# Attention phase: engine choice for the Q/K projection evacuations, and the pacing of rotary, normalisation and projection fill work

A Trainium2 kernel in raw Bass for eight cores, reviewed for correctness before it was run.

## The reference

~~~python
import numpy as np
import jax
import jax.numpy as jnp
def _softmax(x, axis=-1):
    return jax.nn.softmax(x, axis=axis)
def _gelu(x):
    return jax.nn.gelu(x, approximate=True)
def _silu(x):
    return jax.nn.silu(x)
def _sigmoid(x):
    return jax.nn.sigmoid(x)
def _layernorm(x, axis=-1, eps=1e-5):
    m = jnp.mean(x, axis=axis, keepdims=True)
    v = jnp.var(x, axis=axis, keepdims=True)
    return (x - m) / jnp.sqrt(v + eps)
def _scatter_add(tgt, idx, src, axis=0):
    return tgt.at[idx].add(src)
def _segment_sum(src, seg, n):
    return jax.ops.segment_sum(src, seg, n)
kernel_name = 'mk_seq_postln_d1_jaxref_1024_76fb9e'
def setup_inputs(seed: int = 0):
    np.random.seed(seed)
    _w = jnp.asarray
    def _L0_attn_setup():
        import jax, jax.numpy as jnp
        import numpy as np
        N_HEADS = 16
        ROPE_BASE = 10000.0
        def _rope_tables(seq_len, d_head, dtype):
            inv_freq = 1.0 / ROPE_BASE ** (jnp.arange(0, d_head, 2, dtype=jnp.float32) / d_head)
            t = jnp.arange(seq_len, dtype=jnp.float32)
            freqs = t[:, None] * inv_freq[None, :]
            return (jnp.cos(freqs).astype(dtype), jnp.sin(freqs).astype(dtype))
        def _apply_rope(x, cos, sin):
            half = x.shape[-1] // 2
            x1, x2 = (x[..., :half], x[..., half:])
            return jnp.concatenate([x1 * cos - x2 * sin, x2 * cos + x1 * sin], axis=-1)
        key = jax.random.key(seed)
        k1, k2, k3 = jax.random.split(key, 3)
        d_model = 1024
        x = jax.random.normal(k1, (2, 2048, d_model), dtype=jnp.float32)
        w_qkv = jax.random.normal(k2, (d_model, 3 * d_model), dtype=jnp.float32) * d_model ** (-0.5)
        w_out = jax.random.normal(k3, (d_model, d_model), dtype=jnp.float32) * d_model ** (-0.5)
        return {'x': x, 'w_qkv': w_qkv, 'w_out': w_out}
    _L0_attn_in = _L0_attn_setup()
    def _L0_ffn_setup():
        import jax, jax.numpy as jnp
        import numpy as np
        HIDDEN = 1024
        INNER = 4096
        def _weight_quant(w):
            scale = 1.0 / jnp.clip(jnp.mean(jnp.abs(w)), 1e-05)
            wq = jnp.clip(jnp.round(w * scale), -1.0, 1.0) / scale
            return w + jax.lax.stop_gradient(wq - w)
        def _act_quant(x):
            scale = 127.0 / jnp.clip(jnp.max(jnp.abs(x), axis=-1, keepdims=True), 1e-05)
            xq = jnp.clip(jnp.round(x * scale), -128.0, 127.0) / scale
            return x + jax.lax.stop_gradient(xq - x)
        def _bitlinear(x, w):
            return jnp.einsum('bsi,oi->bso', _act_quant(x), _weight_quant(w))
        key = jax.random.key(seed)
        k0, k1, k2, k3 = jax.random.split(key, 4)
        x = jax.random.normal(k0, (4, 2048, HIDDEN), dtype=jnp.float32)
        w_gate = jax.random.normal(k1, (INNER, HIDDEN), dtype=jnp.float32) / np.sqrt(HIDDEN)
        w_up = jax.random.normal(k2, (INNER, HIDDEN), dtype=jnp.float32) / np.sqrt(HIDDEN)
        w_down = jax.random.normal(k3, (HIDDEN, INNER), dtype=jnp.float32) / np.sqrt(INNER)
        return {'x': x, 'w_gate': w_gate, 'w_up': w_up, 'w_down': w_down}
    _L0_ffn_in = _L0_ffn_setup()
    _d = {
        "L0_attn_x": _L0_attn_in["x"],
        "L0_attn_w_qkv": _L0_attn_in["w_qkv"],
        "L0_attn_w_out": _L0_attn_in["w_out"],
        "L0_ffn_w_gate": _L0_ffn_in["w_gate"],
        "L0_ffn_w_up": _L0_ffn_in["w_up"],
        "L0_ffn_w_down": _L0_ffn_in["w_down"],
    }
    _x0 = _d["L0_attn_x"]
    _d["L0_attn_x"] = jax.random.normal(jax.random.fold_in(jax.random.key(seed), 1), (8, 2048, 1024), dtype=_x0.dtype)
    del _x0
    return _d
def reference(L0_attn_x, L0_attn_w_qkv, L0_attn_w_out, L0_ffn_w_gate, L0_ffn_w_up, L0_ffn_w_down):
    def _L0_attn_ref(x, w_qkv, w_out):
        import jax, jax.numpy as jnp
        import numpy as np
        N_HEADS = 16
        ROPE_BASE = 10000.0
        def _rope_tables(seq_len, d_head, dtype):
            inv_freq = 1.0 / ROPE_BASE ** (jnp.arange(0, d_head, 2, dtype=jnp.float32) / d_head)
            t = jnp.arange(seq_len, dtype=jnp.float32)
            freqs = t[:, None] * inv_freq[None, :]
            return (jnp.cos(freqs).astype(dtype), jnp.sin(freqs).astype(dtype))
        def _apply_rope(x, cos, sin):
            half = x.shape[-1] // 2
            x1, x2 = (x[..., :half], x[..., half:])
            return jnp.concatenate([x1 * cos - x2 * sin, x2 * cos + x1 * sin], axis=-1)
        B, S, D = x.shape
        H = N_HEADS
        dh = D // H
        scale = dh ** (-0.5)
        qkv = x @ w_qkv
        q, k, v = jnp.split(qkv, 3, axis=-1)
        def to_heads(t):
            return t.reshape(B, S, H, dh).transpose(0, 2, 1, 3)
        q, k, v = (to_heads(q), to_heads(k), to_heads(v))
        cos, sin = _rope_tables(S, dh, x.dtype)
        q = _apply_rope(q, cos, sin)
        k = _apply_rope(k, cos, sin)
        scores = jnp.einsum('bhqd,bhkd->bhqk', q, k) * scale
        causal = jnp.tril(jnp.ones((S, S), dtype=bool))
        scores = jnp.where(causal, scores, jnp.finfo(scores.dtype).min)
        attn = jax.nn.softmax(scores, axis=-1)
        out = jnp.einsum('bhqk,bhkd->bhqd', attn, v)
        out = out.transpose(0, 2, 1, 3).reshape(B, S, D)
        return out @ w_out
    def _L0_ffn_ref(x, w_gate, w_up, w_down):
        import jax, jax.numpy as jnp
        import numpy as np
        HIDDEN = 1024
        INNER = 4096
        def _weight_quant(w):
            scale = 1.0 / jnp.clip(jnp.mean(jnp.abs(w)), 1e-05)
            wq = jnp.clip(jnp.round(w * scale), -1.0, 1.0) / scale
            return w + jax.lax.stop_gradient(wq - w)
        def _act_quant(x):
            scale = 127.0 / jnp.clip(jnp.max(jnp.abs(x), axis=-1, keepdims=True), 1e-05)
            xq = jnp.clip(jnp.round(x * scale), -128.0, 127.0) / scale
            return x + jax.lax.stop_gradient(xq - x)
        def _bitlinear(x, w):
            return jnp.einsum('bsi,oi->bso', _act_quant(x), _weight_quant(w))
        gate = jax.nn.silu(_bitlinear(x, w_gate))
        up = _bitlinear(x, w_up)
        return _bitlinear(gate * up, w_down)
    x = L0_attn_x
    x = _layernorm(x + _L0_attn_ref(x, L0_attn_w_qkv, L0_attn_w_out), axis=-1)
    x = _layernorm(x + _L0_ffn_ref(x, L0_ffn_w_gate, L0_ffn_w_up, L0_ffn_w_down), axis=-1)
    return x
~~~

## The kernel before

This version passed the check below.

Parts that the change does not touch are left out, as marked.

~~~python
import contextlib
import numpy as np
import ml_dtypes
import concourse.bass as bass
import concourse.mybir as mybir
from concourse.bass_utils import run_bass_kernel_spmd
F32 = mybir.dt.float32
F16 = mybir.dt.float16
BF16 = mybir.dt.bfloat16
FP8 = mybir.dt.float8e4
AF = mybir.ActivationFunctionType
ALU = mybir.AluOpType
AXX = mybir.AxisListType.X
S = 2048
D = 1024
H = 16
DH = 64
NP = 8
INNER = 4096
NT = 16
NW = INNER * D
CSTAB = 25.0
UN = 2048
INV2PI = float(np.float32(1.0 / (2.0 * np.pi)))
TPI_HI = float(np.float32(2.0 * np.pi))
TPI_LO = float(np.float32(2.0 * np.pi - np.float64(np.float32(2.0 * np.pi))))
PI_CL = float(np.nextafter(np.float32(np.pi), np.float32(0.0)))
# ... lines 28 to 30 left out
CONST_VALS = [0.0, -CSTAB, 1e-5, RND16, -RND16]
NCST = 16
SB0 = 16512
SBEND = 229368
class Lane:
# ... lines 36 to 41 left out
    def need(self, after):
        want = []
        for tok in after:
            if tok is None:
                continue
            sem, val = tok
            if self.seen.get(sem.name, 0) >= val:
                continue
            self.seen[sem.name] = val
            want = [w for w in want if w[0].name != sem.name] + [tok]
        return want
    def do(self, fn, *after):
# ... lines 54 to 81 left out
class Slot:
    def __init__(self, sem):
        self.sem = sem
        self.n = 0
    def tok(self):
        return (self.sem, self.n)
def build_program():
    nc = bass.Bass("TRN2", target_bir_lowering=False)
    d_x = nc.dram_tensor("x", [S, D], F32, kind="ExternalInput").ap()
    d_xu = nc.dram_tensor("xu", [8, 128, UN], F32, kind="ExternalInput").ap()
    d_wqk = nc.dram_tensor("wqk", [8, 128, UN], F32, kind="ExternalInput").ap()
    d_wv = nc.dram_tensor("wv", [4, 128, UN], F32, kind="ExternalInput").ap()
    d_wo = nc.dram_tensor("wo", [4, 128, UN], F32, kind="ExternalInput").ap()
    d_wg = nc.dram_tensor("wg", [16, 128, UN], F32, kind="ExternalInput").ap()
    d_wu = nc.dram_tensor("wu", [16, 128, UN], F32, kind="ExternalInput").ap()
    d_wd = nc.dram_tensor("wd", [16, 128, UN], F32, kind="ExternalInput").ap()
    d_cst = nc.dram_tensor("cst", [128, NCST], F32, kind="ExternalInput").ap()
    d_pos = nc.dram_tensor("pos", [128, 512], F32, kind="ExternalInput").ap()
    d_ones = nc.dram_tensor("ones", [128, 128], F32, kind="ExternalInput").ap()
    d_out = nc.dram_tensor("out", [S, D], F32, kind="ExternalOutput").ap()
    d_tern = [nc.dram_tensor(f"tern{m}", [128, 16 * UN], FP8, kind="Internal").ap()
              for m in range(2)]
    d_aor = nc.dram_tensor("aor", [NP, 128, S], BF16, kind="Internal").ap()
    d_hq = nc.dram_tensor("hqs", [NT, 128, INNER], F16, kind="Internal").ap()
    d_y1 = nc.dram_tensor("y1s", [NT, 128, D], F32, kind="Internal").ap()
    d_tab = nc.dram_tensor("tab", [3, 32, S], BF16, kind="Internal").ap()
    es = contextlib.ExitStack()
    with es:
        def sem(name):
            return es.enter_context(nc.semaphore(name))
        pe = Lane(sem("pe"), False)
        act = Lane(sem("act"), True)
        dve = Lane(sem("dve"), True)
        pool = Lane(sem("pool"), True)
# ... lines 116 to 131 left out
        K = 1024
# ... lines 133 to 141 left out
        O = 2208
# ... lines 143 to 154 left out
        V = at("V", o_V, [128, NT, H * DH], BF16)
        QK = [[at("QK", o_QK + (2 * b + w) * 4 * K, [128, S], BF16) for w in range(2)] for b in range(3)]
        cosT = at("cosT", o_cs, [128, S], BF16)
        sinT = at("sinT", o_cs + 4 * K, [128, S], BF16)
        E = [at("E", o_E + i * 2 * K, [128, 2, 512], BF16) for i in range(5)]
# ... lines 160 to 167 left out
        NR = 7
# ... lines 169 to 171 left out
        TG = at("TG", o_xT, [128, 8, 4096], FP8)
        TD = at("TD", o_V, [128, 32, 1024], FP8)
        TU = at("TU", o_ring, [128, 8, 4096], FP8)
# ... lines 175 to 191 left out
        def banks(name, n=1):
            return es.enter_context(nc.psum_tensor(name, [128, n * 512], F32))[:]
        SC = [banks(f"sc_{i}", 2) for i in range(2)]
        AV = [banks(f"av_{i}") for i in range(2)]
        SU = banks("su")
        PJ = banks("pj")
        G = [SC[0][:, i * 512:(i + 1) * 512] for i in range(2)]
        U = [SC[1][:, i * 512:(i + 1) * 512] for i in range(2)]
        DN = AV
        OP = PJ
# ... lines 202 to 221 left out
        NK = 4
# ... lines 223 to 261 left out
        a4 = dve.do(lambda e: e.tensor_scalar(tb[4], tb[3], -RND32, 0.0, ALU.add, ALU.add), a3)
        a5 = dve.do(lambda e: e.scalar_tensor_tensor(tb[5], tb[4], -TPI_HI, tb[2], ALU.mult, ALU.add), a4)
        a6 = dve.do(lambda e: e.scalar_tensor_tensor(tb[6], tb[4], -TPI_LO, tb[5], ALU.mult, ALU.add), a5)
        a7 = dve.do(lambda e: e.tensor_scalar(tb[7], tb[6], PI_CL, -PI_CL, ALU.min, ALU.max), a6)
        b1 = act.do(lambda e: e.activation(tbb[0], tb[7], AF.Sin), a7)
        b2 = act.do(lambda e: e.activation(tbb[1], tb[7], AF.Sin, scale=-1.0), a7)
        b3 = act.do(lambda e: e.activation(tb[1], tb[7], AF.Sin, scale=0.5), a7)
        a8 = dve.do(lambda e: e.tensor_tensor(tb[3], tb[1], tb[1], ALU.mult), b3)
        a9 = dve.do(lambda e: e.tensor_scalar(tbb[2], tb[3], -2.0, 1.0, ALU.mult, ALU.add), a8)
        s_t = slots("tb", 2)
        for k, tk in ((1, b2), (0, b1), (2, a9)):
            for q in range(4):
                pool.dma(s_t[0], d_tab[k][:, q * 512:(q + 1) * 512],
                         tbb[k][q * 32:(q + 1) * 32, :], tk)
        tt = s_t[0].tok()
        for b in range(4):
            pool.dma(s_t[1], cosT[b * 32:(b + 1) * 32, :], d_tab[2], tt)
            pool.dma(s_t[1], sinT[b * 32:(b + 1) * 32, :], d_tab[0 if b % 2 else 1], tt)
        t_tab = s_t[1].tok()
        t_tabw = s_t[0].tok()
        t_onb = pool.do(lambda e: e.memset(onesb, 1.0))
        alt = {"n": 0}
        def cast(dst, i, tk, *after):
            srcap = ring[i]
            if len(dst.shape) == 3:
                srcap = srcap.rearrange("p (a b) -> p a b", a=dst.shape[1])
            alt["n"] += 1
            if alt["n"] > 7 or (alt["n"] > 2 and alt["n"] % 2 == 1):
                t = dve.do(lambda e: e.tensor_copy(dst, srcap), tk, *after)
            else:
                t = act.do(lambda e: e.activation(dst, srcap, AF.Copy), tk, *after)
            free[i] = t
            top_up(i)
            return t
        wqk_free = [None, None]
        t_wqk = {}
        t_x = {}
        t_wv = []
        nx = 0
        nv = 0
        for kd in kinds:
            i, tk = take()
            if kd == "qk":
                t_wqk[0] = cast(wqk[0], i, tk)
            elif kd == "x":
                nb, hf = nx // 2, nx % 2
                nx += 1
                t_x[(nb, hf)] = cast(xT[:, hf * 4:hf * 4 + 4, nb * 512:(nb + 1) * 512], i, tk)
            else:
                n, hf = nv // 2, nv % 2
                t_wv.append(cast(wv[:, hf * 4:hf * 4 + 4, n * 512:(n + 1) * 512], i, tk))
                nv += 1
        pj_free = {"pj": None, "su": None}
        s_sw = slots("sw", 2)
        swp_free = [None] * 2
        qk_free = [None] * 3
        t_rope = {}
        fill = []
        def proj_group(c, w, nb, bk="pj"):
            B = PJ if bk == "pj" else SU
            out = []
            for kc in range(8):
                def one(kc=kc):
                    toks = []
                    if kc == 0:
                        while c not in t_wqk:
                            bg_item()
                        toks = [t_wqk[c], t_x[(nb, 0)], t_x[(nb, 1)], pj_free[bk]]
                    cuts = ((0, 128),) if c == 0 else ((0, 64), (64, 128))
                    for a, z in cuts:
                        fn = lambda e, a=a, z=z: e.matmul(
                            B[a:z, :], wqk[c % 2][:, kc, w * 128 + a:w * 128 + z],
                            xT[:, kc, nb * 512:(nb + 1) * 512], start=(kc == 0), stop=(kc == 7))
                        if kc == 7 and z == 128:
                            t = pe.do(fn)
                        else:
                            pe.quiet(fn, *toks)
                    if kc < 7:
                        return
                    dst = QK[c % 3][w][:, nb * 512:(nb + 1) * 512]
                    t2 = act.do(lambda e: e.activation(dst, B, AF.Copy), t, qk_free[c % 3])
                    pj_free[bk] = t2
                    if w == 0 and nb == 3:
                        wqk_free[c % 2] = t
                    if nb == 3:
                        rope(c, w, t2)
                out.append(one)
            return out
        def rope(c, w, t2):
            X, W = QK[c % 3][w], swp[w]
            def swap(bs):
                for b in bs:
                    o = b ^ 1
                    pool.dma(s_sw[w], W[b * 32:(b + 1) * 32, :], X[o * 32:(o + 1) * 32, :], t2, swp_free[w])
                if bs[0]:
                    later(11 if c else 5, lambda: finish(s_sw[w].tok()))
            def finish(ts):
                r1 = dve.do(lambda e: e.tensor_tensor(W, W, sinT, ALU.mult), ts, t_tab)
                r2 = dve.do(lambda e: e.tensor_tensor(X, X, cosT, ALU.mult))
                r3 = dve.do(lambda e: e.tensor_tensor(X, X, W, ALU.add), r1, r2)
                swp_free[w] = r3
                t_rope[(c, w)] = r3
            later(1 if c == 0 else 2, lambda: swap((0, 1)))
            later(1 if c == 0 else 3, lambda: swap((2, 3)))
        clock = {"n": 0}
        todo = []
        def later(n, fn):
            todo.append((clock["n"] + n, fn))
        def tick():
            clock["n"] += 1
            due = [f for d, f in todo if d <= clock["n"]]
            todo[:] = [(d, f) for d, f in todo if d > clock["n"]]
            for f in due:
                f()
        def flush():
            while todo:
                tick()
        def pair_proj(c):
            out = []
            for w in (1, 0):
                for nb in range(4):
                    out += proj_group(c, w, nb)
            return out
        t_part = [None] * 3
        thr_due = []
        def run_thr():
            while thr_due:
                m = thr_due.pop(0)
                if t_thr[m] is None:
                    thresholds(m)
        hold = {}
        t_wo = []
        t_thr = [None] * 3
        f8n = {"n": 0}
        s_f8 = slots("f8", 4)
        f8tok = [None] * 4
        cmp_free = [None, None]
        t_tern = [[], [], []]
        t_wvdone = {}
        def bg_item():
            u = seq.pop(0)
            i, tk = hold.pop((u[1], u[2])) if kept(u) else take()
            if u[0] == "qk":
                c = u[1]
                t_wqk[c] = dve.do(lambda e: e.tensor_copy(wqk[c % 2],
                                  ring[i].rearrange("p (a b) -> p a b", a=8)), tk, wqk_free[c % 2])
                free[i] = t_wqk[c]
                later(2, lambda: top_up(i))
                return
            kind, m, n = u
            if kind == "A":
                t = dve.do(lambda e: e.tensor_reduce(part[:, m, n:n + 1], ring[i], AXX, ALU.add,
                                                     apply_absolute_value=True), tk)
                t_part[m] = t
                if n >= 16 - NK and m < 2:
                    hold[(m, n)] = (i, t)
                else:
                    free[i] = t
                    later(2, lambda: top_up(i))
                if n == 15:
                    later(3, lambda: thr_due.append(m))
                return
            while t_thr[m] is None:
                if len(fill) % 8 == 0:
                    if m not in thr_due:
                        thr_due.append(m)
                    run_thr()
                else:
                    fill.pop(0)()
            k = f8n["n"] % 2
            k4 = f8n["n"] % 4
            f8n["n"] += 1
            rs = wsc[:, m * 4:m * 4 + 1]
            t1 = dve.do(lambda e: e.tensor_scalar(cmp_[k], ring[i], rs, F8_STEP, ALU.mult, ALU.min, saturate=False),
                        tk, t_thr[m], cmp_free[k], t_wvdone["t"])
            t2 = dve.do(lambda e: e.tensor_scalar(f8o[k4], cmp_[k], -F8_STEP, 1.0 / F8_STEP,
                                                  ALU.max, ALU.mult, saturate=False),
                        t1, f8tok[k4])
            cmp_free[k] = t2
            free[i] = t2
            slot = s_f8[k4]
            f8tok[k4] = (slot.sem, slot.n + 16)
            t_tern[m].append(f8tok[k4])
            def store():
                sp.dma(slot, d_tern[m][:, n * UN:(n + 1) * UN], f8o[k4], t2)
                top_up(i)
            later(2, store)
        def thresholds(m):
            a = dve.do(lambda e: e.tensor_reduce(tiny[:, m:m + 1], part[:, m, :], AXX, ALU.add), t_part[m])
# ... lines 451 to 454 left out
            pj_free["pj"] = t1
            t2 = dve.do(lambda e: e.reciprocal(tiny[:, 8 + m:9 + m], me), t1)
            t_thr[m] = dve.do(lambda e: e.tensor_scalar(wsc[:, m * 4:m * 4 + 1], tiny[:, 8 + m:9 + m], F8_STEP, None,
                                                        ALU.mult), t2)
        VB = [SC[i // 2][:, (i % 2) * 512:(i % 2 + 1) * 512] for i in range(4)]
        vb_free = [None] * 4
# ... lines 461 to 463 left out
        for nb in range(4):
# ... lines 465 to 468 left out
            for hf in range(2):
                for tq in range(4 * nb, 4 * nb + 4):
                    b = vn % 4
                    vn += 1
                    for kc in range(8):
# ... lines 474 to 481 left out
                        else:
                            t = pe.do(fn)
                    dst = V[:, tq, hf * 512:(hf + 1) * 512]
                    sv = VB[b]
                    vb_free[b] = act.do(lambda e, dst=dst, sv=sv: e.activation(dst, sv, AF.Copy), t)
                    t_V[(tq, hf)] = vb_free[b]
                    if nb >= 1:
# ... lines 489 to 494 left out
        SC = [t.rearrange("p (a b) -> p a b", a=2) for t in SC]
        LAG = 3
        NE = 5
        steps = [(c, j, kc) for c in range(NP) for j in range(4) for kc in range(4 * j + 3)]
        def parts_of(s):
            c, j, kc = steps[s]
# ... lines 501 to 513 left out
        ao_tok = {}
        nfill = 0.0
        for c in range(1, NP):
            fill += pair_proj(c)
        bgdone = 0.0
        bgrate = len(seq) / float(nstep - 52)
        blk = {"n": 0}
        t_lastsc = None
        def scores(s):
            c, j, kc = steps[s]
            Q, Kt = QK[c % 3]
            out = SC[s % 2]
            toks = [t_rope[(c, 0)], t_rope[(c, 1)], t_exp.get(s - 2)]
            if s < 2:
                toks += [vb_free[2 * s], vb_free[2 * s + 1]]
            ps = parts_of(s)
            for k, lo, at_ in ps:
                for hh in range(2):
                    p0 = hh * 64
                    fn = lambda e, p0=p0, hh=hh, k=k, lo=lo, at_=at_: e.matmul(
                        out[:, hh, at_:at_ + 512 - lo], Kt[p0:p0 + 64, k * 128:(k + 1) * 128],
                        Q[p0:p0 + 64, j * 512 + lo:(j + 1) * 512], start=True, stop=True)
                    if hh == 1 and k == ps[-1][0]:
                        t = pe.do(fn)
                    else:
                        pe.quiet(fn, *toks)
                        toks = []
            Et = E[s % NE]
            more = [t_av.get(s - NE)]
            if s < NE:
                more += [t_tabw]
            a, z = ps[0][2], ps[-1][2] + 512 - ps[-1][1]
            t2 = act.do(lambda e: e.activation(Et[:, :, a:z], out[:, :, a:z], AF.Exp,
                                               bias=c_(4), scale=0.125), t, *more)
            t_exp[s] = t2
            if len(ps) == 2:
                tri = Et.rearrange("p a (b q) -> p a b q", q=256)[:, :, :, 0:128]
                t2 = pool.do(lambda e: e.affine_select(tri, tri, [[0, 2], [0, 2], [1, 128]], ALU.is_ge, 0.0,
                                                       base=0, channel_multiplier=-1), t2)
            elif kc >= 4 * j:
                tri = Et[:, :, a:a + 128]
                t2 = pool.do(lambda e: e.affine_select(tri, tri, [[0, 2], [1, 128]], ALU.is_ge, 0.0,
                                                       base=0, channel_multiplier=-1), t2)
            t_E[s] = t2
            return t
        def attend(s):
            c, j, kc = steps[s]
            n = 4 * c + j
            sp_ = kc == 4 * j + 2
            todo_ = [(0, s)] if kc == 0 else [(0, s), (1, s - 1), (1, s)] if kc == 1 else [(0, s), (1, s)]
            for what, q in todo_:
                ps = parts_of(q)
                for k, lo, at_ in ps:
                    for hh in range(2):
                        dst = (AV[n % 2], SU)[what][hh * 64:(hh + 1) * 64, lo:512]
                        w = (V[:, k, (2 * c + hh) * 64:(2 * c + hh + 1) * 64], onesb)[what]
                        end = sp_ and q == s and k == ps[-1][0]
                        fn = lambda e, hh=hh, w=w, dst=dst, q=q, k=k, lo=lo, at_=at_, end=end: e.matmul(
                            dst, w, E[q % NE][:, hh, at_:at_ + 512 - lo], start=k == 0, stop=end)
                        toks = []
                        if what == 0 and hh == 0:
                            toks = [t_E[s], t_V[(k, c // 4)], t_onb]
                            if k == 0:
                                toks += [av_free[n % 2]]
                        if what == 1 and hh == 0 and k == 0:
                            toks = [su_free]
                        if what == 1 and hh == 1 and k == ps[-1][0]:
                            t_av[q] = pe.do(fn)
                        else:
                            pe.quiet(fn, *toks)
            if sp_:
                finish_block(c, j, n, t_av[s])
        def finish_block(c, j, n, t):
            nonlocal su_free
            p = n % 2
            more = [t_tabw] if n < 2 else []
            e1 = act.do(lambda e: e.activation(Lb[p], SU, AF.Ln), t, *more)
            su_free = e1
            e2 = act.do(lambda e: e.activation(Rb[p], Lb[p], AF.Exp, scale=-1.0), e1, r_free[p])
            def norm():
                o = ao[p]
                n2 = dve.do(lambda e: e.tensor_tensor(o, AV[p], Rb[p], ALU.mult), e2, ao_last[p], *more)
                r_free[p] = n2
                av_free[p] = n2
                def store():
                    ao_tok[(c, j)] = ao_last[p] = sp.dma(s_ao[p], d_aor[c][:, j * 512:(j + 1) * 512], o, n2)
                later(2, store)
            later(4 if c < NP - 1 else 2, norm)
        s_w = slots("w2", 8)
        t_w = [[None] * 4, [None] * 4]
        def load_w(m, dst, cells, q, *after):
            n = cells // 4
            t_w[m][q] = sp.dma(s_w[4 * m + q], dst[:, n * q:n * (q + 1), :],
                                 d_tern[m][:, q * 8192:(q + 1) * 8192].rearrange(
                                     "p (a b) -> p a b", a=n), *after, *t_tern[m])
        s_in = slots("in", 4)
        s_out = slots("ot", 2)
        aot_free = [None, None]
        xt_free = [None, None]
        t_in = {}
        def load_tile(t):
            p = t % 2
            a = sp.dma(s_in[p], aot[p], d_aor.rearrange("c p s -> p c s")[:, :, t * 128:(t + 1) * 128],
                      aot_free[p], *[ao_tok[(c, t // 4)] for c in range(NP)])
            b = sp.dma(s_in[2 + p], xt[p], d_x[t * 128:(t + 1) * 128, :], xt_free[p])
            t_in[t] = (a, b)
        op_free = None
        s_xr = Slot(sem("xr"))
        s_hr = slots("hr", 4)
        xraw_free = [None]
        hraw_free = [None] * 4
        t_xraw = {}
        t_hraw = {}
        g_free = [None, None]
        u_free = [None, None]
        dn_free = [None, None]
        sg_free = [None, None]
        h_free = [None] * 8
        hq_free = [None] * 8
        xq_free = None
        xqT_free = [None, None]
        y1_free = [[], []]
        yr_free = [None, None]
        s_y1 = slots("y1", 2)
        s_yr = slots("yr", 2)
        s_hs = slots("hs", 4)
        t_y1s = {}
        t_yr = {}
        t_hs_ = {}
        LAGD = 4
        gmean, umean, dmean = wsc[:, 2:3], wsc[:, 6:7], wsc[:, 10:11]
        def col(t, i):
            k = (t % 5) * 36 + i
            return st[:, k:k + 1]
        def cols(t, i, n):
            k = (t % 5) * 36 + i
            return st[:, k:k + n]
        tk1 = {}
        t_y1 = {}
        t_xq = {}
        t_xqT = {}
        t_hq = {}
        t_hqT = {}
        t_h2 = {}
        t_hqs = {}
        bank_free = {}
        def cols2(t, i, n):
            k = (t % 2) * 20 + i
            return st2[:, k:k + n]
        t_stat = {}
        t_dn = {}
        t_hs = {}
        def outproj(t, hf, cs=range(8)):
            nonlocal op_free
            p = t % 2
            y = y1[p]
            for c in cs:
                fn = lambda e, c=c: e.matmul(OP, aot[p][:, c, :], wo[:, c, hf * 512:(hf + 1) * 512],
                                             start=(c == 0), stop=(c == 7))
                if c == 0:
                    pe.quiet(fn, t_in[t][0], *t_wo, op_free)
                elif c < 7:
                    pe.quiet(fn)
                else:
                    tm = pe.do(fn)
            if cs[-1] < 7:
                return
            a = dve.do(lambda e: e.tensor_tensor(y[:, hf * 512:(hf + 1) * 512], OP,
# ... lines 682 to 691 left out
        def norm1(t, mode):
            y = y1[t % 2]
            def rstd():
                if mode == "early":
                    a = act.do(lambda e: e.activation(col(t, 14), col(t, 13), AF.Ln, bias=c_(5)), tk1[t])
                    return act.do(lambda e: e.activation(col(t, 15), col(t, 14), AF.Exp, scale=-0.5), a)
                a = act.do(lambda e: e.activation(col(t, 14), col(t, 13), AF.Sqrt, bias=c_(5)), tk1[t])
                return dve.do(lambda e: e.reciprocal(col(t, 15), col(t, 14)), a)
            def scale(b):
# ... lines 701 to 709 left out
            def quant(g):
                t_xq[t] = act.do(lambda e: e.activation(xq[0], y, AF.Identity, bias=c_(6), scale=col(t, 18)),
                                 g, xq_free)
                y1_free[t % 2] = [t_y1s[t], t_xq[t]]
                xturn(t)
            if mode == "early":
                later(1, lambda: done.append(scale(rstd())))
                later(5, lambda: quant(done.pop(0)))
            elif mode == "apart":
                done.append(rstd())
# ... lines 720 to 733 left out
        def gateup(t, n):
            b = n % 2
            x_ = xqT[t % 2]
            for dst, W, wt in ((G[b], TG, t_w[0][n // 2]), (U[b], TU, t_w[1][n // 2])):
                fr = g_free[b] if dst is G[b] else u_free[b]
                for kc in range(8):
                    fn = lambda e, kc=kc, dst=dst, W=W: e.matmul(
                        dst, x_[:, kc, :], W[:, n, kc * 512:(kc + 1) * 512],
                        start=(kc == 0), stop=(kc == 7))
                    if kc == 0:
# ... lines 744 to 748 left out
                if W is TG:
                    a = act.do(lambda e: e.activation(sg[b], G[b], AF.Silu, scale=col(t, 19)),
                               tm, t_hs[t], sg_free[b])
                    g_free[b] = a
# ... lines 753 to 761 left out
        def hquant(t, gs=range(4)):
# ... lines 763 to 771 left out
            for g in gs:
                for n in (2 * g, 2 * g + 1):
                    t_hq[n] = act.do(lambda e, n=n: e.activation(hq[:, n, :], h[:, n, :], AF.Identity,
                                                                 bias=c_(6), scale=col(t, 32)),
                                     t_hqs[t], hq_free[n])
# ... lines 777 to 817 left out
        def evac(t, banks_, tm):
            y = yr[t % 2]
            o = y2[0]
            for hf in range(2):
                sl = slice(hf * 512, (hf + 1) * 512)
                a = dve.do(lambda e, sl=sl, hf=hf: e.scalar_tensor_tensor(
                    o[:, sl], banks_[hf], dsc[:, t:t + 1], y[:, sl], ALU.mult, ALU.add),
                    tm[hf], t_yr[t], s_out[0].tok())
                bank_free[id(banks_[hf])] = a
                b = dve.do(lambda e, sl=sl, hf=hf: e.bn_stats(cols2(t, 6 * hf, 6), o[:, sl]), a)
            yr_free[t % 2] = a
            t_stat[t] = dve.do(lambda e: e.bn_aggr(cols2(t, 12, 2), cols2(t, 0, 12)), b)
        def norm2(t):
            o = y2[0]
            a = act.do(lambda e: e.activation(cols2(t, 14, 1), cols2(t, 13, 1), AF.Sqrt, bias=c_(5)), t_stat[t])
            b = dve.do(lambda e: e.reciprocal(cols2(t, 15, 1), cols2(t, 14, 1)), a)
            for hf in range(2):
# ... lines 835 to 842 left out
        t_td = {}
        t_op = {}
        def dload(i):
            t_ds[i] = sp.dma(s_ds[i % 2], dstg[i % 2], d_wd[i], ds_free[i % 2])
        def dunit(i, step):
            k = i % 2
            if step == 0:
                rs = wsc[:, 8:9]
                t_op[i] = dve.do(lambda e: e.tensor_scalar(dcmp[k], dstg[k], rs, F8_STEP, ALU.mult, ALU.min,
                                                           saturate=False), t_ds[i], t_thr[2], dcmp_free[k])
                ds_free[k] = t_op[i]
                if i + 2 < 16:
                    dload(i + 2)
            else:
                o = TD[:, 2 * i:2 * i + 2, :].rearrange("p a b -> p (a b)")
                t_td[i] = dcmp_free[k] = dve.do(lambda e: e.tensor_scalar(o, dcmp[k], -F8_STEP, 1.0 / F8_STEP,
                                                                          ALU.max, ALU.mult, saturate=False),
                                                t_op[i], end1[0])
        stage = {"tg": 0, "tu": 0, "wo": 0, "in": 0}
        wo_in = []
        def tu(q):
            load_w(1, TU, 8, q, free[q])
        def put_wo(q):
            i, tk = wo_in[q]
            t_wo.append(dve.do(lambda e: e.tensor_copy(wo[:, 2 * q:2 * q + 2, :],
                                                       ring[i].rearrange("p (a b) -> p a b", a=2)),
                               tk, *wqk_free, *swp_free))
            free[i] = t_wo[-1]
            if i < 4:
                tu(i)
        def last_pair(s):
            nonlocal op_free, xq_free
            if not stage["tg"] and not fill:
                stage["tg"] = 1
                for q in range(4):
                    later(1 + 4 * q, lambda q=q: load_w(0, TG, 8, q, wqk_free[(NP - 1) % 2]))
            if not stage["tu"] and not seq and t_thr[2] is not None:
                stage["tu"] = 1
                wo_in.extend(take() for q in range(4))
                held = [i for i, tk in wo_in]
                for n, q in enumerate(q for q in range(4) if q not in held):
                    later(2 + 3 * n, lambda q=q: tu(q))
            if stage["tu"] and not stage["wo"] and all((NP - 1, w) in t_rope for w in range(2)):
                stage["wo"] = 1
                for q in range(4):
                    later(1 + q, lambda q=q: put_wo(q))
            if stage["wo"] and not stage["in"] and len(t_wo) == 4 and (NP - 1, 0) in ao_tok:
                stage["in"] = 1
                xt_free[:] = [free[4], free[5]]
                aot_free[:] = [free[4], free[5]]
                xq_free = free[4]
                xraw_free[0] = free[5]
                ds_free[0] = free[6]
                y1_free[:] = [[cmp_free[0]], [cmp_free[1]]]
                yr_free[:] = [None, None]
                op_free = pj_free["pj"]
                load_tile(0)
                load_tile(1)
                n = 7
                for t in range(2):
                    for hf in range(2):
                        for a in range(2):
                            later(n, lambda t=t, hf=hf, a=a: outproj(t, hf, range(4 * a, 4 * a + 4)))
                            n += 1
                    if t == 0:
                        later(n, lambda: norm1(0, "early"))
                later(n + 5, lambda: xtrans(0))
                later(n + 5, lambda: norm1(1, "early"))
        skip = -1
        for s in range(nstep + LAG):
            if s < nstep:
                c, j, kc = steps[s]
                if j == 0 and kc == 0:
                    while not all((c, w) in t_rope for w in range(2)):
                        if fill and len(fill) > 64 * (NP - 1 - c):
                            fill.pop(0)()
                        tick()
                    if c > 0:
                        qk_free[(c - 1) % 3] = t_lastsc
                t_lastsc = scores(s)
                nfill += 2.7 if c == 0 else 1.78
                while fill and nfill >= 1:
                    if s == skip:
                        break
                    nfill -= 1
                    fill.pop(0)()
                    if len(fill) % 8 == 0:
                        skip = s + 1
                        break
                if len(fill) % 8 == 0:
                    run_thr()
            if s >= LAG:
                attend(s - LAG)
            tick()
            if c >= NP - 2:
                last_pair(s)
            bgdone += bgrate
            while seq and bgdone >= 1:
                bgdone -= 1
                bg_item()
        end1 = [(pe.sem, pe.n), (act.sem, act.n)]
        flush()
        assert 0 in t_xqT and 1 in t_xq
        ds_free[1] = r_free[1]
        g_free[:] = [t_exp[nstep - 2]] * 2
        u_free[:] = [t_exp[nstep - 1]] * 2
        bank_free[id(DN[0])], bank_free[id(DN[1])] = av_free
        dload(0)
        dload(1)
        for t in range(NT + LAGD):
            td = t - LAGD
            if t < NT:
                if t + 2 < NT:
                    outproj(t + 2, 0)
                if t == LAGD - 1:
                    pass
                if td >= 0:
                    yload(td)
                for n in range(8):
                    if 0 < t <= LAGD and n in (1, 2, 3):
                        hquant(t - 1, [n])
                    gateup(t, n)
                    if parts and n < 2:
                        parts.pop(0)()
                    if t < LAGD:
                        dunit(4 * t + n // 2, n % 2)
                    if n == 1 and t + 2 < NT:
                        outproj(t + 2, 1)
                    if td >= 0 and n % 2 == 0:
                        htrans(td, n // 2)
                    if n == 3 and td >= 1:
                        norm2(td - 1)
                    if n == 5 and t + 1 < NT:
                        xtrans(t + 1)
                    if n == 7 and t + 2 < NT:
                        norm1(t + 2, "apart" if t < LAGD else "whole")
                if t == LAGD - 1:
                    for g in range(4):
                        hraw_free[g] = t_op[14]
                        hturn(0, g)
                hquant(t, [0] if t < LAGD else range(4))
                if td >= 0:
                    tm = down(td, DN)
                    if t + 1 < NT:
                        evac(td, DN, tm)
                    else:
                        held = (td, DN, tm)
            else:
                B = DN if (t - NT) % 2 else G
                if t == NT:
                    bank_free[id(G[0])], bank_free[id(G[1])] = g_free
                yload(td)
                for g in range(4):
                    htrans(td, g)
                tm = down(td, B, td == NT - 1)
                evac(*held)
                norm2(held[0])
                held = (td, B, tm)
        evac(*held)
        norm2(held[0])
        block = es.enter_context(nc.Block())
# ... lines 1004 to 1013 left out
        def _(e):
            act.emit(e)
        @block.vector
        def _(e):
# ... lines 1018 to 1028 left out
def kernel(L0_attn_x, L0_attn_w_qkv, L0_attn_w_out, L0_ffn_w_gate, L0_ffn_w_up,
# ... lines 1030 to 1046 left out
    fr = np.tile(if64, 4)
# ... lines 1048 to 1067 left out
~~~

## The change

The change takes load off ScalarE during attention, where it already runs every softmax exponential. For head pairs after the first, the Q/K projection result in PSUM is copied to SBUF by VectorE instead. The deferred rotary finish and the deferred block normalisation get more ticks, so that VectorE does not reach them before their inputs are ready and stall the queue behind them. Projection work is also fed to TensorE slightly faster during the first pair, to give later pairs a larger lead.

~~~diff
--- before.py
+++ after.py
@@ -338,9 +338,12 @@
                             pe.quiet(fn, *toks)
                     if kc < 7:
                         return
                     dst = QK[c % 3][w][:, nb * 512:(nb + 1) * 512]
-                    t2 = act.do(lambda e: e.activation(dst, B, AF.Copy), t, qk_free[c % 3])
+                    if c == 0:
+                        t2 = act.do(lambda e: e.activation(dst, B, AF.Copy), t, qk_free[c % 3])
+                    else:
+                        t2 = dve.do(lambda e: e.tensor_copy(dst, B), t, qk_free[c % 3])
                     pj_free[bk] = t2
                     if w == 0 and nb == 3:
                         wqk_free[c % 2] = t
                     if nb == 3:
@@ -353,9 +356,9 @@
                 for b in bs:
                     o = b ^ 1
                     pool.dma(s_sw[w], W[b * 32:(b + 1) * 32, :], X[o * 32:(o + 1) * 32, :], t2, swp_free[w])
                 if bs[0]:
-                    later(11 if c else 5, lambda: finish(s_sw[w].tok()))
+                    later(15 if c else 5, lambda: finish(s_sw[w].tok()))
             def finish(ts):
                 r1 = dve.do(lambda e: e.tensor_tensor(W, W, sinT, ALU.mult), ts, t_tab)
                 r2 = dve.do(lambda e: e.tensor_tensor(X, X, cosT, ALU.mult))
                 r3 = dve.do(lambda e: e.tensor_tensor(X, X, W, ALU.add), r1, r2)
@@ -597,9 +600,9 @@
                 av_free[p] = n2
                 def store():
                     ao_tok[(c, j)] = ao_last[p] = sp.dma(s_ao[p], d_aor[c][:, j * 512:(j + 1) * 512], o, n2)
                 later(2, store)
-            later(4 if c < NP - 1 else 2, norm)
+            later(6 if c < NP - 1 else 2, norm)
         s_w = slots("w2", 8)
         t_w = [[None] * 4, [None] * 4]
         def load_w(m, dst, cells, q, *after):
             n = cells // 4
@@ -919,9 +922,9 @@
                         tick()
                     if c > 0:
                         qk_free[(c - 1) % 3] = t_lastsc
                 t_lastsc = scores(s)
-                nfill += 2.7 if c == 0 else 1.78
+                nfill += 3.0 if c == 0 else 1.78
                 while fill and nfill >= 1:
                     if s == skip:
                         break
                     nfill -= 1
~~~

## The check

The check is the build for the chip, then a run in the instruction-level simulator with its race detector on. The run must end, and the outputs must be finite and agree with the reference within bounds. The ways it can end:

A. it passes
B. a data race: two accesses to the same memory (SBUF, PSUM or DRAM) that nothing orders, a PSUM bank conflict among them
C. a semaphore race: a wait that different increments can meet, or an increment or clear that is not ordered with a wait and can change what the wait sees
D. deadlock or hang: instructions wait on each other for ever, whether the build finds the cycle, the simulator stops, or the run times out
E. NaN or inf turns up in an output or on the way
F. wrong values: finite, but they differ from the reference by more than the check allows
G. a read of memory that was never written or still holds another tile's data, or an access out of bounds
H. the build refuses the kernel: no space, an operand or instruction that the hardware rules do not allow, or a check of the builder such as low-precision accumulation
I. the chip stops the program with an error

## The review, before the run

**AV banks and the later norm (least trusted).** `AV[n % 2]` is written by TensorE in `attend` and read by VectorE in `norm`. The only guard on reuse is `toks += [av_free[n % 2]]` at `k == 0`. That list entry is a Python value, and `norm` updates it only when its `later` callback runs. The callback must therefore run before block n+2 emits its first `attend`.

`steps` gives each block `4 * j + 3` steps: 3, 7, 11, 15. Take block n = 4c+3 (j=3) with last step L.
- `attend(L)` is emitted in iteration L+3, and `finish_block` calls `later(..., norm)` with the clock at C.
- Block n+1 is j=0 of the next pair: steps L+1 to L+3.
- Block n+2 starts at step L+4, so its first `attend` is emitted in iteration L+7.
- One `tick()` follows `attend` in each of iterations L+3 to L+6, so the clock is C+4 at that point.

With delay 4, `norm` ran on the fourth tick, just in time. With delay 6 it runs at the end of iteration L+8. The first two `attend` calls of block n+2 have already been emitted by then.

The extra ticks of the `while not all((c, w) in t_rope ...)` loop cannot help. They fall in iteration L+1, before `finish_block` is called. No other call advances the clock in this window.

So for c = 0 to 6, TensorE starts block 4c+5 in `AV[1]` waiting on the token of block 4c+1's norm. The VectorE read `tensor_tensor(o, AV[p], Rb[p], ALU.mult)` of block 4c+3 is still to come. No TensorE token can name it, because it has not been emitted yet.

In the other direction, `n2` waits on `e2`, `ao_last[p]` and its VectorE predecessors. An intervening projection evacuation could order it after some of the new matmuls. It would not order it against the `attend(L+5)` matmuls emitted just before it or those that follow. TensorE writes and a VectorE read meet in one PSUM bank with nothing ordering them. The sums of block 4c+3 may also be overwritten before they are normalised.

The first case is c=0: L=35, the overwrite is emitted at iteration 42 and the read at 43. The j=0, 1 and 2 blocks are followed by 7, 11 and 15 steps, so delay 6 is safe there. The last pair keeps delay 2.

**PJ evacuation on VectorE.** The copy waits on `t` and `qk_free[c % 3]`. `pj_free[bk] = t2` carries the VectorE token to the next group, to `thresholds` and to `op_free`. One PSUM input with a bf16 SBUF output is legal. Safe.

**Rotary finish.** The swap DMAs wait on `t2`, which also covers the earlier evacuations of the same VectorE queue. `r1` waits on `ts`, so `r2` on X follows both the copies and the DMA reads. Delay 15 puts the finish about 17 ticks after the last evacuation. The same `swp[w]` is needed again at least about 21 steps later, so `swp_free[w]` is current. `scores` still needs `t_rope`, and the wait loop ticks until it appears. Safe.

**Fill rate 3.0.** 36 steps allow about 108 of 448 items, so pair 2 is partly projected when pair 1 starts. Pair 3 reuses QK buffer 0 only after about 11 more steps. By then `qk_free[(c - 1) % 3] = t_lastsc` is set. The skip rule caps a group at one per two steps, so the rate is reachable. Safe for QK. Filling faster also makes `wqk_free` current sooner.

**SU, Lb, Rb, ao.** `su_free` is set at once in `finish_block`. `Rb[1]` is next written around iteration L+13, after the delayed norm has set `r_free`. Safe.

**Semaphores, space, numerics.** No new semaphore or buffer is added. Tokens remain per-engine counts, and all emitted waits point to earlier instructions, so no cycle is seen. The copy's numerics are unchanged.

Chances: A 3%, B 90%, C 1%, D 1%, E 1%, F 3%, G 0.5%, H 0.4%, I 0.1%.

Forecast: B.

## The result

The version failed with a data race.

~~~text
PsumBankConflict: PSUM bank conflict (core 0): DVE READ(av_1) and the earlier PE WRITE(av_1) both use PSUM bank 5, partitions 0-31, and nothing orders them: the earlier instruction is PE instruction #838 and engine DVE is only synchronized with PE instructions through #833. Two engines may not access one 2048-byte PSUM bank within the same 32-partition quadrant at the same time, reads included and whether or not their bytes overlap (here partitions 0-63 on PE and 0-127 on DVE): the bank is one single-ported RAM per partition and the hardware does not arbitrate. On trn2 the NEFF runs to completion and NRT reports TRAINIUM_NC_ERROR_TYPE_PSUM_COLLISION (NRT_EXEC_COMPLETED_WITH_ERR, code 1004), a colliding read can return corrupted data and a colliding Activation or DVE write is mostly dropped; measured for every pairing of a PE write, an Activation read or write and a DVE read or write in one block, clean across quadrants and across banks. Order the two with a semaphore wait, or put them on different banks. (neuron-cc's scheduler fences such pairs, in a pass concourse does not run; Tile serializes the accesses to each PSUM bank.)
Prior Instruction I-1960 :  PE Matmult out=[dt.float32@av_1_set:[[512, 64], [1, 512]]] in=[dt.bfloat16@E_20_62_set:[[1024, 128], [1, 512]], dt.bfloat16@V_11_53_set+1152:[[16384, 128], [1, 64]]] start_tensor_calc=False stop_tensor_calc=False tile_size=(128, 64) tile_position=(0, 0) 
Current Instruction I-9260 : DVE TensorTensor wait:S[ao1]>=16 out=[dt.bfloat16@ao_30_72_set:[[512, 128], [1, 512]]] in=[dt.float32@av_1_set:[[512, 128], [1, 512]], dt.float32@Rb_28_70_set:[[512, 128], [1, 512]]] op=AluOpType.mult  update:S[dve]++1
~~~

## The repair

A later version passed the same check. Against the failing version:

~~~diff
--- before.py
+++ after.py
@@ -595,19 +595,19 @@
             e2 = act.do(lambda e: e.activation(Rb[p], Lb[p], AF.Exp, scale=-1.0), e1, r_free[p])
             def norm():
                 o = ao[p]
                 n2 = dve.do(lambda e: e.tensor_tensor(o, AV[p], Rb[p], ALU.mult), e2, ao_last[p], *more)
                 r_free[p] = n2
                 av_free[p] = n2
                 def store():
                     ao_tok[(c, j)] = ao_last[p] = sp.dma(s_ao[p], d_aor[c][:, j * 512:(j + 1) * 512], o, n2)
                 later(2, store)
-            later(6 if c < NP - 1 else 2, norm)
+            later(4 if c < NP - 1 else 2, norm)
         s_w = slots("w2", 8)
         t_w = [[None] * 4, [None] * 4]
         def load_w(m, dst, cells, q, *after):
             n = cells // 4
             t_w[m][q] = sp.dma(s_w[4 * m + q], dst[:, n * q:n * (q + 1), :],
                                  d_tern[m][:, q * 8192:(q + 1) * 8192].rearrange(
                                      "p (a b) -> p a b", a=n), *after, *t_tern[m])
         s_in = slots("in", 4)
         s_out = slots("ot", 2)
~~~

## Why

The fault is `later(6 if c < NP - 1 else 2, norm)`. Reuse of the two AV banks is guarded only by `toks += [av_free[n % 2]]` in `attend`. `norm` puts its token into that list only when its deferred call runs. So the norm of block n must be emitted before block n+2 emits its first `attend`.

The steps of one pair are 3 + 7 + 11 + 15 = 36. Block 3 (c=0, j=3) ends at step 35.
- `attend(35)` is called in loop iteration 38. It calls `finish_block` with the clock at C.
- Block 4 (c=1, j=0) is steps 36 to 38. Block 5 (c=1, j=1) starts at step 39 and uses `AV[1]` again.
- Each iteration ends with one `tick()`. Delay 4 runs the norm at the end of iteration 41, and delay 6 at the end of iteration 43.
- `attend(39)` is emitted in iteration 42 and `attend(40)` in iteration 43, both before the delayed norm.

`attend(39)` therefore took block 1's token from `av_free[1]`, and TensorE did not wait for block 3's read before it wrote the bank again.

The tool text fits this pair:
- The DVE instruction waits `S[ao1]>=16`, which is one finished store from `ao[1]`. That is the norm of block 3, since block 1 made the first such store.
- The matmul's weights start at V offset 1152 = 1 × 1024 + 2 × 64. That means k=1, c=1, hh=0, and the output is partitions 0-63. With bank `av_1` and step 40, this is the first matmul of `attend(40)`.

The gap between #833 and #838 can be counted too. At 3.0 per step for 36 steps and 1.78 for seven more, the fill total is 120.46 in iteration 42. The fifteenth group of eight ends there, and `skip = s + 1` keeps iteration 43 free of fill. After that group's last matmul come two matmuls of `attend(39)`, two of `scores(43)`, and then the one named, five further on. So #833 is, by this count, the matmul that the VectorE evacuation waited for. This assumes that the numbers count matmuls, that step 43 has one part and that no `thresholds` call falls between; `parts_of` and `thresholds` are partly left out.

The missing wait is TensorE's, on VectorE's read. The k=0 matmuls of block 5 have `start=k == 0` and come before #838 on the same in-order engine. In the simulated order, block 3's sums in partitions 0-63 were already replaced when the norm read them. Making VectorE wait for #838 would at most quiet this one report: the later `AV[1]` matmuls of block 5 would still not wait for the read, and the norm would still use the wrong data.

The repair restores `later(4 if c < NP - 1 else 2, norm)`. The norm is then emitted at the end of iteration 41. `attend(39)` finds its token in `av_free[1]`, so TensorE waits for the read. This is a real cure, but with no slack: 5 would run the norm at the end of iteration 42, after `attend(39)` (not run).

The repair's diff leaves the VectorE evacuation, the rotary delay of 15 and the fill rate of 3.0 in place, and that version passed. They did not cause the race. The evacuation and the fill rate bear on the TensorE numbers in the report.

The run stopped at the first conflict. The same arithmetic gives it for c = 1 to 6 at j=3, but no run shows that. The output values of the failing version, and why the tool named the k=1 matmul rather than the k=0 one, are not shown either.

## On a chip

It would do harm on a chip. The Trainium skill's page on PSUM says that a TensorE write meeting a VectorE read in one bank and quadrant is not arbitrated: the run completes with status 1004 and the read can return wrong data. Even without a collision, the code lets block 5's `start=True` matmuls overwrite block 3's sums before they are normalised.

## The review in hindsight

The forecast was right, and it named the bank, the lines and the first case (the norm of block 3 against block 5 in `AV[1]`). The deciding step was to treat `av_free` as a value that the builder sets when a callback runs, and then to count ticks: "With delay 6 it runs at the end of iteration L+8", against a first `attend` in L+7. It also checked that the extra ticks of the `t_rope` wait loop fall before `finish_block`, which closes the one way the count could have shifted.

One point was left open that could have been counted: "An intervening projection evacuation could order it after some of the new matmuls." With the fill rates and the skip rule, the last evacuation before this norm follows a group that ends in iteration 42, before `attend(39)`. In the first case it therefore orders the norm after none of block 5's `AV[1]` matmuls. This does not affect the forecast.

## What to carry to other kernels

Where a builder keeps "buffer is free" tokens in ordinary variables and emits the freeing read through a delayed callback, the delay is part of the synchronisation. When a delay changes, count in emission order that the callback runs before the next user of that buffer fetches the token, and do it for the shortest block that can follow. If the token is stale, ask which direction of order is missing: a wait on the reader's side may quiet a bank check while the data has already been overwritten.
